# Slot-limit buffer ordering in the early groups of the edge-placement stage

A Trainium2 kernel in raw Bass, reviewed for correctness before it was run.

## The reference

~~~python
import numpy as np
import jax
import jax.numpy as jnp
def _softmax(x, axis=-1):
    return jax.nn.softmax(x, axis=axis)
def _gelu(x):
    return jax.nn.gelu(x, approximate=True)
def _silu(x):
    return jax.nn.silu(x)
def _sigmoid(x):
    return jax.nn.sigmoid(x)
def _layernorm(x, axis=-1, eps=1e-05):
    m = jnp.mean(x, axis=axis, keepdims=True)
    v = jnp.var(x, axis=axis, keepdims=True)
    return (x - m) / jnp.sqrt(v + eps)
def _scatter_add(tgt, idx, src, axis=0):
    return tgt.at[idx].add(src)
def _segment_sum(src, seg, n):
    return jax.ops.segment_sum(src, seg, n)
kernel_name = 'mk_gnn_preln_d1_gnn_r8_da88e5'
def setup_inputs(seed: int=0):
    np.random.seed(seed)
    _w = jnp.asarray
    def _rec_inputs():
        import jax
        import jax.numpy as jnp
        _gk = jax.random.key(seed)
        x = -0.000202 + 1 * jax.random.normal(jax.random.fold_in(_gk, 1), (12500, 128), jnp.float32)
        _s = jax.random.randint(jax.random.fold_in(_gk, 2), (200000,), 0, 12500, jnp.int32)
        _d = jax.random.randint(jax.random.fold_in(_gk, 3), (200000,), 0, 12500, jnp.int32)
        _loop = jnp.arange(12500, dtype=jnp.int32)
        src = jnp.concatenate([_s, _d, _loop])
        dst = jnp.concatenate([_d, _s, _loop])
        _o = jnp.argsort(dst, stable=True)
        src = src[_o]
        dst = dst[_o]
        edge_attr_64 = -5.3897e-05 + 0.999841 * jax.random.normal(jax.random.fold_in(_gk, 11), (412500, 64), jnp.float32)
        return (x, src, dst, edge_attr_64)
    x, src, dst, edge_attr_64 = _rec_inputs()
    def _L0_gnn_setup():
        import jax, jax.numpy as jnp
        import numpy as np
        N, E, D, DE, H = (6250, 50000, 128, 64, 8)
        EPS = 1e-05
        SLOPE = 0.2
        key = jax.random.key(seed)
        ks = jax.random.split(key, 16)
        def lin(k, fan_in, fan_out):
            return (jax.random.normal(k, (fan_in, fan_out), jnp.float32) / np.sqrt(fan_in)).astype(jnp.float32)
        return {'node_features': jax.random.normal(ks[0], (N, D), jnp.float32), 'edge_features': jax.random.normal(ks[1], (E, DE), jnp.float32), 'Wn': lin(ks[2], D, D), 'bn': jnp.zeros((D,), jnp.float32), 'Wq': lin(ks[3], D, D), 'bq': jnp.zeros((D,), jnp.float32), 'Wk': lin(ks[4], D, D), 'bk': jnp.zeros((D,), jnp.float32), 'Wv': lin(ks[5], D, D), 'bv': jnp.zeros((D,), jnp.float32), 'We': lin(ks[6], DE, D), 'be': jnp.zeros((D,), jnp.float32), 'A1': lin(ks[7], 3 * D, D), 'b1': jnp.zeros((D,), jnp.float32), 'A2': lin(ks[8], D, H), 'b2': jnp.zeros((H,), jnp.float32), 'gamma': jnp.ones((D,), jnp.float32), 'beta': jnp.zeros((D,), jnp.float32), 'edge_index': jax.random.randint(ks[9], (2, E), 0, N, dtype=jnp.int32)}
    _L0_gnn_all = _L0_gnn_setup()
    _L0_gnn_in = {k: v for k, v in _L0_gnn_all.items() if k in ('Wn', 'bn', 'Wq', 'bq', 'Wk', 'bk', 'Wv', 'bv', 'We', 'be', 'A1', 'b1', 'A2', 'b2', 'gamma', 'beta')}
    del _L0_gnn_all
    return {'x': x, 'src': src, 'dst': dst, 'edge_attr_64': edge_attr_64, 'L0_gnn_Wn': _L0_gnn_in['Wn'], 'L0_gnn_bn': _L0_gnn_in['bn'], 'L0_gnn_Wq': _L0_gnn_in['Wq'], 'L0_gnn_bq': _L0_gnn_in['bq'], 'L0_gnn_Wk': _L0_gnn_in['Wk'], 'L0_gnn_bk': _L0_gnn_in['bk'], 'L0_gnn_Wv': _L0_gnn_in['Wv'], 'L0_gnn_bv': _L0_gnn_in['bv'], 'L0_gnn_We': _L0_gnn_in['We'], 'L0_gnn_be': _L0_gnn_in['be'], 'L0_gnn_A1': _L0_gnn_in['A1'], 'L0_gnn_b1': _L0_gnn_in['b1'], 'L0_gnn_A2': _L0_gnn_in['A2'], 'L0_gnn_b2': _L0_gnn_in['b2'], 'L0_gnn_gamma': _L0_gnn_in['gamma'], 'L0_gnn_beta': _L0_gnn_in['beta']}
def reference(x, src, dst, edge_attr_64, L0_gnn_Wn, L0_gnn_bn, L0_gnn_Wq, L0_gnn_bq, L0_gnn_Wk, L0_gnn_bk, L0_gnn_Wv, L0_gnn_bv, L0_gnn_We, L0_gnn_be, L0_gnn_A1, L0_gnn_b1, L0_gnn_A2, L0_gnn_b2, L0_gnn_gamma, L0_gnn_beta):
    import jax
    import jax.numpy as jnp
    def _L0_gnn_ref(node_features, edge_features, Wn, bn, Wq, bq, Wk, bk, Wv, bv, We, be, A1, b1, A2, b2, gamma, beta, edge_index):
        import jax, jax.numpy as jnp
        import numpy as np
        N, E, D, DE, H = (6250, 50000, 128, 64, 8)
        EPS = 1e-05
        SLOPE = 0.2
        num_nodes = node_features.shape[0]
        h = node_features @ Wn + bn
        q = node_features @ Wq + bq
        k = node_features @ Wk + bk
        v = node_features @ Wv + bv
        eh = edge_features @ We + be
        src, tgt = (edge_index[0], edge_index[1])
        attn_in = jnp.concatenate([q[src], k[tgt], eh], axis=-1)
        hmid = jax.nn.leaky_relu(attn_in @ A1 + b1, SLOPE)
        scores = jax.nn.leaky_relu(hmid @ A2 + b2, SLOPE)
        w = jax.nn.softmax(scores.mean(axis=-1), axis=0)
        out = jax.ops.segment_sum(w[:, None] * v[tgt], src, num_segments=num_nodes)
        y = h + out
        mu = y.mean(axis=-1, keepdims=True)
        var = y.var(axis=-1, keepdims=True)
        return gamma * (y - mu) / jnp.sqrt(var + EPS) + beta
    edge_index = jnp.stack([src, dst])
    h = jnp.maximum(_layernorm(x, axis=-1), 0.0)
    x = x + _L0_gnn_ref(h, edge_attr_64, L0_gnn_Wn, L0_gnn_bn, L0_gnn_Wq, L0_gnn_bq, L0_gnn_Wk, L0_gnn_bk, L0_gnn_Wv, L0_gnn_bv, L0_gnn_We, L0_gnn_be, L0_gnn_A1, L0_gnn_b1, L0_gnn_A2, L0_gnn_b2, L0_gnn_gamma, L0_gnn_beta, edge_index)
    return x
_drawn_inputs = setup_inputs
def setup_inputs(seed=0):
    import zlib
    import numpy as np
    out = dict(_drawn_inputs(seed))
    spreads = {'L0_gnn_bn': (0.0, 0.1),
     'L0_gnn_bq': (0.0, 0.8),
     'L0_gnn_bk': (0.0, 0.8),
     'L0_gnn_bv': (0.0, 2.0),
     'L0_gnn_be': (0.0, 0.8),
     'L0_gnn_b1': (0.0, 0.8),
     'L0_gnn_b2': (0.0, 0.8),
     'L0_gnn_gamma': (1.0, 0.2),
     'L0_gnn_beta': (0.0, 0.1)}
    factors = {'edge_attr_64': 48.162,
     'L0_gnn_Wq': 54.797,
     'L0_gnn_Wk': 8.0,
     'L0_gnn_Wv': 64.0,
     'L0_gnn_We': 55.587,
     'L0_gnn_A1': 55.174,
     'L0_gnn_A2': 55.423}
    for name, (base, spread) in spreads.items():
        noise = np.random.default_rng([zlib.crc32(name.encode()), seed]).standard_normal(out[name].shape)
        drawn = base * np.exp(spread * noise) if base else spread * noise
        out[name] = jnp.asarray(drawn.astype(out[name].dtype))
    for name, factor in factors.items():
        out[name] = (out[name] * factor).astype(out[name].dtype)
    return out
~~~

## The kernel before

This version failed with a data race:

~~~text
RaceCondition: Single-core race (core 0)
WRITE(limit) without proper synchronization with prior op READ(limit) which is DVE instruction #488, but this WRITE is only synchronized with DVE instructions through #487.
Prior Instruction I-5616 : DVE TensorTensor wait:S[limit_ready]>=1 out=[dt.int32@slot_i_set:[[32, 128], [1, 8]]] in=[dt.float32@slot_f_set:[[32, 128], [1, 8]], dt.float32@limit_set:[[8, 128], [1, 8]]] op=AluOpType.min  update:S[slot_ready]++1
Current Instruction I-5621 : DVE TensorScalarPtr out=[dt.float32@limit_set:[[8, 128], [1, 8]]] in=[dt.bfloat16@bkt_all_set+8:[[3224, 128], [1, 8]], 2304, 1791] op0=AluOpType.mult reverse0=False op1=AluOpType.add reverse1=False apply_transpose=False is_tensor_scalar_addr=False is_scalar_tensor_tensor=False is_tensor_tensor_scan=False negate_second_output=False  update:S[limit_ready]++1
~~~

Parts that the change does not touch are left out, as marked.

~~~python
from contextlib import ExitStack
import concourse.bass as bass
from concourse import mybir
P = 128
PER = 8
GE = P * PER
UNROLL = 4
COPIES = 4
HALF = PER // 2
WIN = 64
EPS = 1e-5
SLOPE = 0.2
PIECES = 2
PART = 18
CHUNKS = PIECES * PART
UNIT = 4
UNITS = CHUNKS // UNIT
CAP = PART * P
FILLED = 14
TAIL = PART - FILLED
EARLY = 96
PAIR = 2 * UNITS
RING = 6
SEG = 64
AHEAD = 2
ALU = mybir.AluOpType
ACT = mybir.ActivationFunctionType
# ... lines 28 to 30 left out
AX_X = mybir.AxisListType.X
AX_XY = mybir.AxisListType.XY
RMAX = bass.bass_isa.ReduceOp.max
RADD = bass.bass_isa.ReduceOp.add
# ... lines 35 to 52 left out
def gnn_layer(nc, x, src, dst, edge, Wn, bn, Wq, bq, Wk, bk, Wv, bv, We, be, A1, b1, A2, b2,
              gamma, beta, out):
    N, D = x.shape
    E, DE = edge.shape
    H = A2.shape[1]
    assert D == P and DE == P // 2 and WIN + DE == P
    FULL = E // GE
    LAST = FULL
    NG = FULL + 1
    TAIL0 = E - GE
    AGAIN = FULL * GE - TAIL0
    TR = N // P
    NREM = N - TR * P
    NT = TR + 1
    NPAD = NT * P
    NBK = NT + 1
    ROWS = NBK * CAP
    RW = 272
    U0 = D + 1
    ZROWS = -(-(N + P) // P) * P
    CH = -(-NG // P)
    NU = NT * UNITS
    assert E % GE and N % P and NT % 2 == 0 and PAIR % RING == 0
    q_tab = nc.dram_tensor("q_tab", [NPAD, D], F32).ap()
    kv_tab = nc.dram_tensor("kv_tab", [NPAD, 2 * D], F32).ap()
    CUT = UNROLL * (NG // (PIECES * UNROLL)) + AHEAD
    slots_tab = [nc.dram_tensor(f"slots{h}", [ROWS, RW], F32).ap() for h in range(PIECES)]
    acc = [nc.dram_tensor(f"acc{r}", [ZROWS, D], F32).ap() for r in range(COPIES)]
# ... lines 81 to 85 left out
    with ExitStack() as ctx:
        def sb(name, shape, dt=F32):
            return ctx.enter_context(nc.sbuf_tensor(name, shape, dt))
        def sem(name):
            return ctx.enter_context(nc.semaphore(name))
# ... lines 91 to 117 left out
        NB = 4
        NSTEP = TR // NB
        assert TR % NB == 1
        with ExitStack() as st:
            def tmp(name, shape, dt=F32):
                return st.enter_context(nc.sbuf_tensor(name, shape, dt))
            def psum(name, shape):
                return st.enter_context(nc.psum_tensor(name, shape, F32))
# ... lines 126 to 183 left out
            N_FILLED = 13
            N_MADE = N_FILLED + 10
            N_READY = 12
            ON_DVE = NB - 1
            LOADS = 16
            FIRST_LOADS = 7
            LOOP_END = 16
# ... lines 191 to 491 left out
        LOOPS_END = UNROLL * (LAST // UNROLL)
# ... lines 493 to 496 left out
        with ExitStack() as st:
            def tmp(name, shape, dt=F32):
                return st.enter_context(nc.sbuf_tensor(name, shape, dt))
            def psum(name, shape):
                return st.enter_context(nc.psum_tensor(name, shape, F32))
# ... lines 502 to 542 left out
            slot_chain = sem("slot_chain")
            slot_ready = sem("slot_ready")
            limit_ready = sem("limit_ready")
            row_made = sem("row_made")
# ... lines 547 to 551 left out
            NSEG = -(-NG // SEG)
            with nc.Block() as block:
# ... lines 554 to 566 left out
                        sp.dma_start(slots_tab[h][bass.ds(t * CAP + FILLED * P, TAIL * P), :].rearrange("(p c) f -> p c f", p=P),
                                     no_row[:]).then_inc(emptied[h], 16)
                    def load_edges(s, u):
                        e0 = group_edges(s)
                        if at_least(s, UNROLL):
                            sp.wait_ge(edge_turned, s - (UNROLL - 1))
                            sp.sem_inc(passed, 1)
                        sp.dma_start(edges[:, u, :, :], edge[bass.ds(e0, GE), :].rearrange("(p j) f -> p j f", p=P)
                                     ).then_inc(edges_in[u], 16)
                    def load(s, u):
                        if in_group(s, AHEAD):
                            load_edges(s + AHEAD, (u + AHEAD) % UNROLL)
                        if at_least(s, UNROLL):
                            sp.wait_ge(row_made, s * HALF - (UNROLL - 1) * HALF)
                        sp.sem_inc(passed, 1)
                        row = sp.value_load(base_i[0:1, bass.ds(s, 1)], min_val=0, max_val=N - WIN)
                        sp.dma_start(win[WIN:P, u, 0, :], kv_tab[bass.ds(row, WIN), :]).then_inc(win_in[u], 16)
                        sp.dma_start(win[0:WIN, u, 1, :], kv_tab[bass.ds(row, WIN), :]).then_inc(win_in[u], 16)
                    flag = sp.value_load(local_i[0:1, 0:1], min_val=0, max_val=1)
                    with sp.If(flag):
                        load_indices(0)
                        load_edges(0, 0)
                        load_edges(1, 1)
                        def load_and_empty(s, u, h, first, n):
                            load(s, u)
                            for i in range(n):
                                empty((s - first) * n + i, h)
                        one_by_one(0, UNROLL, load)
                        looped(sp, 4, 8, load)
                        load_indices(1)
                        looped(sp, 8, 56, lambda s, u: load_and_empty(s, u, 0, 8, 2))
                        empty(TR - 1, 0)
                        looped(sp, 56, 72, load)
                        load_indices(2)
                        looped(sp, 72, 136, lambda s, u: load_and_empty(s, u, 1, 72, 1))
                        load_indices(3)
                        looped(sp, 136, 168, lambda s, u: load_and_empty(s, u, 1, 72, 1))
                        empty(TR - 1, 1)
                        looped(sp, 168, 200, load)
                        for c in range(4, NSEG):
                            load_indices(c)
                            looped(sp, SEG * (c - 1) + 8, SEG * c + 8 if c < NSEG - 1 else LOOPS_END, load)
                        one_by_one(LOOPS_END, NG, load)
                @block.gpsimd
                def _(pool):
                    def scatter(s, u, h):
                        pool.wait_ge(slot_ready, s + 1)
                        pool.wait_ge(lo_done, s + 1)
                        for k in range(0, HALF, 2):
                            pool.wait_ge(row_done, s * HALF + (k + 2))
                            pool.sem_inc(passed, 1)
                            for j in range(2 * k, 2 * k + 4):
                                pool.indirect_dma_start(slots_tab[h], bass.IndirectOffsetOnAxis(slot_i[:, u, j:j + 1], 0),
                                                        rows[:, u, j, :], None).then_inc(scattered[u], 16)
                    flag = pool.value_load(local_i[0:1, 0:1], min_val=0, max_val=1)
                    with pool.If(flag):
                        nc.gpsimd.memset(rows[:], 0.0).then_inc(padded, 1)
                        one_by_one(0, UNROLL, lambda s, u: scatter(s, u, 0))
                        looped(pool, UNROLL, EARLY, lambda s, u: scatter(s, u, 0))
                        pool.wait_ge(emptied[0], 16 * TR)
                        looped(pool, EARLY, CUT - AHEAD, lambda s, u: scatter(s, u, 0))
                        pool.wait_ge(emptied[1], 16 * TR)
                        one_by_one(CUT - AHEAD, CUT - AHEAD + UNROLL, lambda s, u: scatter(s, u, 0 if s < CUT else 1))
                        looped(pool, CUT - AHEAD + UNROLL, LOOPS_END, lambda s, u: scatter(s, u, 1))
                        one_by_one(LOOPS_END, NG, lambda s, u: scatter(s, u, 1))
                        for u in range(UNROLL):
                            pool.wait_ge(scattered[u], 16 * PER * ((NG + UNROLL - 1 - u) // UNROLL))
                @block.tensor
                def _(pe):
                    def turn(s, u):
                        pe.wait_ge(edges_in[u], count(s, u, 16))
                        if at_least(s, 1):
                            pe.wait_ge(feats_ready, s * 2)
                        for k in range(HALF):
                            last = pe.transpose(ps_e[:, k, :], edges[:, u, 2 * k:2 * k + 2, :].rearrange("p j f -> p (j f)"),
                                                ident[:])
                        last.then_inc(edge_turned, 1)
                    def spread(s, u):
                        pe.wait_ge(rel_ready, s + 1)
                        if at_least(s, 1):
                            pe.wait_ge(onehot_ready, s * 2)
                        for k in range(HALF):
                            for x, (p0, p1) in enumerate(((0, WIN), (WIN, P))):
                                last = pe.matmul(ps_rel[p0:p1, k, :],
                                                 rel[:, u, k, x:x + 1].to_broadcast([P, WIN]),
                                                 ident_b[:], start=True, stop=True)
                        last.then_inc(rel_spread, 1)
                    def rank(s, u):
                        pe.wait_ge(hot_ready, s + 1)
                        if at_least(s, 2):
                            pe.wait_ge(based, s - 1)
                        for j in range(PER):
                            pe.matmul(ps_rank[:, u % 2, 0:NBK], before_b[:], hot[:, u, j, :], start=(j == 0), stop=False,
                                      skip_group_check=True)
                        for j in range(PER):
                            last = pe.matmul(ps_rank[:, u % 2, NBK:2 * NBK], ones_b[:], hot[:, u, j, :], start=False,
                                             stop=(j == PER - 1), skip_group_check=True)
                        last.then_inc(rank_made, 1)
                    def prepare(s, u):
                        turn(s, u)
                        spread(s, u)
                        rank(s, u)
                    def make_rows(s, u, k):
                        if k == 0:
                            pe.wait_ge(feats_ready, s * 2 + 2)
                            pe.wait_ge(onehot_ready, s * 2 + 2)
                            pe.wait_ge(win_in[u], count(s, u, 32))
                        if at_least(s, 1):
                            pe.wait_ge(row_done, s * HALF - (HALF - 1 - k))
                        pe.matmul(ps_row[:, k, 0, :], even[:, u, k, :], win[:, u, 0, :], start=True, stop=True)
                        pe.matmul(ps_row[:, k, 1, :], odd[:, u, k, :], win[:, u, 1, :], start=True, stop=True
                                  ).then_inc(row_made, 1)
                    def step(s, u):
                        if in_group(s, AHEAD):
                            prepare(s + AHEAD, (u + AHEAD) % UNROLL)
                        for k in range(HALF):
                            make_rows(s, u, k)
                    flag = pe.value_load(local_i[0:1, 0:1], min_val=0, max_val=1)
                    with pe.If(flag):
                        for s in range(AHEAD):
                            prepare(s, s)
                        group_steps(pe, step)
                @block.scalar
                def _(act):
                    def copy_rel(s, u):
                        act.wait_ge(hot_ready, s + 1)
                        if at_least(s, UNROLL):
                            act.wait_ge(rel_spread, s - (UNROLL - 1))
                        nc.scalar.activation(rel[:, u, :, :], rel_all[:, bass.ds(s, 1), :, :].rearrange("p a k x -> p (a k) x"),
                                             ACT.Copy).then_inc(rel_ready, 1)
                    def copy_feats(s, u):
                        act.wait_ge(edge_turned, s + 1)
                        if at_least(s, UNROLL):
                            act.wait_ge(row_made, s * HALF - (UNROLL - 1) * HALF)
                        nc.scalar.activation(even[0:DE, u, :, :], ps_e[0:DE, :, :], ACT.Copy).then_inc(feats_ready, 1)
                        nc.scalar.activation(odd[WIN:P, u, :, :], ps_e[WIN:P, :, :], ACT.Copy).then_inc(feats_ready, 1)
                    def copy_rows(s, u):
                        if at_least(s, UNROLL):
                            act.wait_ge(scattered[u], count(s, u, 16 * PER, -UNROLL))
                        nc.scalar.activation(rows[:, u, :, D], src_all[:, bass.ds(s, 1), :].rearrange("p a j -> p (a j)"),
                                             ACT.Copy).then_inc(lo_done, 1)
                        for k in range(HALF):
                            act.wait_ge(row_made, s * HALF + (k + 1))
                            nc.scalar.activation(
                                rows[:, u, 2 * k:2 * k + 2, 0:2 * U0].rearrange("p j (a c) -> p j a c", a=2)[:, :, :, 0:D],
                                ps_row[:, k, :, :].rearrange("p j (a c) -> p j a c", a=2), ACT.Copy).then_inc(row_done, 1)
                    def step(s, u):
                        if in_group(s, AHEAD):
                            copy_feats(s + AHEAD, (u + AHEAD) % UNROLL)
                        if in_group(s, AHEAD + 1):
                            copy_rel(s + AHEAD + 1, (u + AHEAD + 1) % UNROLL)
                        copy_rows(s, u)
                    flag = act.value_load(local_i[0:1, 0:1], min_val=0, max_val=1)
                    with act.If(flag):
                        for s in range(AHEAD + 1):
                            copy_rel(s, s)
                        for s in range(AHEAD):
                            copy_feats(s, s)
                        act.wait_ge(padded, 1)
                        group_steps(act, step)
                @block.vector
                def _(dve):
                    def indices(c):
                        g0, g1 = SEG * c, min(SEG * (c + 1), NG)
                        n = g1 - g0
                        dve.wait_ge(index_in, 32 * (c + 1) if c < NSEG - 1 else 32 * c + 64)
                        pairs = dst_all[:, g0:g1, :].rearrange("p g (k x) -> p g k x", x=2)
                        base = base_neg[:, g0:g1].rearrange("p (g k) -> p g k", k=1).to_broadcast([P, n, HALF])
                        nc.vector.tensor_tensor(rel_all[:, g0:g1, :, 0], pairs[:, :, :, 1], base, ALU.add)
                        nc.vector.tensor_tensor(rel_all[:, g0:g1, :, 1], pairs[:, :, :, 0], base, ALU.add)
                        nc.vector.tensor_scalar(bkt_i[:, 0:n, :], src_all[:, g0:g1, :], 7, None, ALU.logical_shift_right
                                                ).then_inc(index_chain, 1)
                        dve.wait_ge(index_chain, 2 * c + 1)
                        nc.vector.tensor_scalar(src_all[:, g0:g1, :], src_all[:, g0:g1, :], P - 1, None, ALU.bitwise_and)
                        nc.vector.tensor_copy(bkt_all[:, g0:g1, :], bkt_i[:, 0:n, :]).then_inc(index_chain, 1)
                        dve.wait_ge(index_chain, 2 * c + 2)
                        if c == NSEG - 1:
                            nc.vector.tensor_tensor(bkt_all[:, LAST, :], bkt_all[:, LAST, :], dump[:], ALU.max
                                                    ).then_inc(index_chain, 1)
                            dve.wait_ge(index_chain, 2 * c + 3)
                    def one_hot(s, u):
                        dve.wait_ge(rel_spread, s + 1)
                        if at_least(s, UNROLL):
                            dve.wait_ge(row_made, s * HALF - (UNROLL - 1) * HALF)
                        nc.vector.tensor_scalar(even[WIN:P, u, :, :], ps_rel[WIN:P, :, :], part[WIN:P, 2:3], None,
                                                ALU.is_equal).then_inc(onehot_ready, 1)
                        nc.vector.tensor_scalar(odd[0:WIN, u, :, :], ps_rel[0:WIN, :, :], part[0:WIN, 2:3], None,
                                                ALU.is_equal).then_inc(onehot_ready, 1)
                    def buckets(s):
                        return bkt_all[:, bass.ds(s, 1), :].rearrange("p a j -> p (a j)")
                    def bucket(s, u):
                        nc.vector.tensor_tensor(hot[:, u, :, :],
                                                iota_f[:, 0:NBK].rearrange("p (a b) -> p a b", a=1).to_broadcast([P, PER, NBK]),
                                                buckets(s).rearrange("p (j o) -> p j o", o=1).to_broadcast([P, PER, NBK]),
                                                ALU.is_equal).then_inc(hot_ready, 1)
                    def compare(s, u):
                        nc.vector.tensor_tensor(alike[:], buckets(s).rearrange("p (j o) -> p j o", o=1).to_broadcast([P, PER, PER]),
                                                buckets(s).rearrange("p (o j) -> p o j", o=1).to_broadcast([P, PER, PER]),
                                                ALU.is_equal).then_inc(alike_ready, 1)
                    def last_free(s, u):
                        nc.vector.tensor_scalar(limit[:], buckets(s), float(CAP), float(FILLED * P - 1), ALU.mult, ALU.add
                                                ).then_inc(limit_ready, 1)
                    def pick(s, u):
                        dve.wait_ge(rank_made, s + 1)
                        if at_least(s, 1):
                            dve.wait_ge(based, s)
                        nc.vector.tensor_tensor(full[:], ps_rank[:, u % 2, 0:NBK], base[:], ALU.add).then_inc(full_ready, 1)
                        dve.wait_ge(alike_ready, s + 1)
                        nc.vector.tensor_tensor(held[:, :, NBK:NBK + PER], alike[:], lower[:], ALU.mult).then_inc(held_ready, 1)
                        dve.wait_ge(full_ready, s + 1)
                        nc.vector.tensor_tensor(held[:, :, 0:NBK], full[:].rearrange("p (a b) -> p a b", a=1).to_broadcast([P, PER, NBK]),
                                                hot[:, u, :, :], ALU.mult).then_inc(held_ready, 1)
                        nc.vector.tensor_tensor(base[:], base[:], ps_rank[:, u % 2, NBK:2 * NBK], ALU.add).then_inc(based, 1)
                        dve.wait_ge(held_ready, s * 2 + 2)
                        nc.vector.tensor_reduce(slot_f[:, u, :], held[:], AX_X, ALU.add).then_inc(slot_chain, 1)
                    def slots(s, u, early):
                        if at_least(s, UNROLL):
                            dve.wait_ge(scattered[u], count(s, u, 16 * PER, -UNROLL))
                        dve.wait_ge(slot_chain, s + 1)
                        if early:
                            dve.wait_ge(limit_ready, s + 1)
                            nc.vector.tensor_tensor(slot_i[:, u, :], slot_f[:, u, :], limit[:], ALU.min).then_inc(slot_ready, 1)
                            return
                        nc.vector.tensor_scalar(slot_i[:, u, :], slot_f[:, u, :], float(ROWS - 1), None, ALU.min
                                                ).then_inc(slot_ready, 1)
                    def count_early():
                        dve.wait_ge(based, EARLY + AHEAD)
                        nc.vector.tensor_tensor(cnt[:, :, 1], base[:], start_f[:], ALU.subtract).then_inc(early_seen, 1)
                        dve.wait_ge(early_seen, 1)
                        nc.vector.tensor_reduce(least[:, 3:4], cnt[:, 0:TR, 1], AX_X, ALU.max).then_inc(early_seen, 1)
                        dve.wait_ge(early_seen, 2)
                    def begin_piece(h):
                        nc.vector.tensor_copy(base[:], start_f[:]).then_inc(base_set, 1)
                        dve.wait_ge(base_set, h + 1)
                    def count_piece(h, groups):
                        dve.wait_ge(based, groups)
                        nc.vector.tensor_tensor(cnt[:, :, h], base[:], start_f[:], ALU.subtract).then_inc(ok_chain, 1)
                    def place(s, u, early):
                        one_hot(s, u)
                        compare(s, u)
                        if early:
                            last_free(s, u)
                        pick(s, u)
                        slots(s, u, early)
                    def step(s, u, early=False):
                        if in_group(s, AHEAD + 1):
                            bucket(s + AHEAD + 1, (u + AHEAD + 1) % UNROLL)
                        if in_group(s, AHEAD):
                            place(s + AHEAD, (u + AHEAD) % UNROLL, early)
                    flag = dve.value_load(local_i[0:1, 0:1], min_val=0, max_val=1)
                    with dve.If(flag):
                        indices(0)
                        begin_piece(0)
                        for s in range(AHEAD + 1):
                            bucket(s, s)
                        for s in range(AHEAD):
                            place(s, s, True)
                        early_step = lambda s, u: step(s, u, True)
                        one_by_one(0, UNROLL, early_step)
                        done = UNROLL
                        for c in range(1, NSEG):
                            there = SEG * (c - 1) + 32
                            if done < EARLY <= there:
                                looped(dve, done, EARLY, early_step)
                                count_early()
                                done = EARLY
                            if done < CUT - AHEAD <= there:
                                looped(dve, done, CUT - AHEAD, step)
                                count_piece(0, CUT)
                                begin_piece(1)
                                done = CUT - AHEAD
                            if done < there:
                                looped(dve, done, there, early_step if there <= EARLY else step)
                            indices(c)
                            done = there
                        looped(dve, done, LOOPS_END, step)
                        one_by_one(LOOPS_END, NG, step)
                        count_piece(1, NG)
                        dve.wait_ge(ok_chain, 2)
                        nc.vector.tensor_reduce(least[:, 0:1], cnt[:, 0:NT - 1, :], AX_XY, ALU.min).then_inc(ok_chain, 1)
                        nc.vector.tensor_reduce(least[:, 1:2], cnt[:], AX_XY, ALU.max).then_inc(ok_chain, 1)
                        dve.wait_ge(ok_chain, 4)
                        nc.vector.tensor_scalar(least[:, 2:3], least[:, 0:1], float(FILLED * P), None, ALU.is_ge
                                                ).then_inc(ok_chain, 1)
                        dve.wait_ge(ok_chain, 5)
                        nc.vector.scalar_tensor_tensor(least[:, 2:3], least[:, 3:4], float(FILLED * P), least[:, 2:3], ALU.is_le, ALU.mult
                                                       ).then_inc(ok_chain, 1)
                        dve.wait_ge(ok_chain, 6)
                        nc.vector.scalar_tensor_tensor(ok_i[:], least[:, 1:2], float(CAP), least[:, 2:3], ALU.is_le, ALU.mult
                                                       ).then_inc(ok_chain, 1)
                        dve.wait_ge(ok_chain, 7)
        def branches(eng, with_slots, with_gather):
            flag = eng.value_load(ok_i[0:1, 0:1], min_val=0, max_val=1)
            with eng.If(flag):
                with_slots()
            with eng.Else():
                with_gather()
        def unit_steps(eng, step):
            for k in range(PAIR):
                step(0, k)
            with eng.Fori(1, NT // 2 - 1) as i:
                for k in range(PAIR):
                    step(i, k)
            for k in range(PAIR):
                step(NT // 2 - 1, k)
            step(NT // 2, 0)
        def has(i, k):
            return (not known(i)) or 0 <= i * PAIR + k < NU
        def past(i, k):
            return (not known(i)) or i * PAIR + k >= 0
        def unit_at(i, k):
            return i + k // PAIR, k % PAIR
        def pieces_of(k):
            m = k % UNITS
            if (m + 1) * UNIT <= PART:
                return [(0, m * UNIT, 0, UNIT)]
            if m * UNIT >= PART:
                return [(1, m * UNIT - PART, 0, UNIT)]
            n = PART - m * UNIT
            return [(0, m * UNIT, 0, n), (1, 0, n, UNIT)]
        def ring_count(i, k, size):
            turn = [16 * len(pieces_of(r)) for r in range(k % size, PAIR, size)]
            return i * sum(turn) + sum(turn[:k // size + 1])
        with ExitStack() as st:
            def tmp(name, shape, dt=F32):
                return st.enter_context(nc.sbuf_tensor(name, shape, dt))
            def psum(name, shape):
                return st.enter_context(nc.psum_tensor(name, shape, F32))
            score = tmp("score", [P, NT * CHUNKS])
            weight = tmp("weight", [P, NT * CHUNKS])
            inside = tmp("inside", [P, NT * CHUNKS])
            top = tmp("top", [P, 1])
            top_all = tmp("top_all", [P, 1])
            shift = tmp("shift", [P, 1])
            total = tmp("total", [P, 1])
            total_all = tmp("total_all", [P, 1])
            inv = tmp("inv", [P, 1])
            u_rows = tmp("u_rows", [P, RING, UNIT, U0])
            lo_b = tmp("lo_b", [P, 3, UNIT], BF16)
            q_rows = tmp("q_rows", [P, 2, D])
            onehot = tmp("onehot", [P, 2, UNIT, P])
            low = tmp("low", [P, 2, UNIT, P])
            mid = tmp("mid", [P, 2, UNIT, P])
            head = tmp("head", [P, CHUNKS, H])
            head2 = tmp("head2", [P, CHUNKS, H])
            VRING = 9
            v_rows = tmp("v_rows", [P, VRING, UNIT, U0])
            spot = tmp("spot", [P, 2, UNIT, P])
            x_rows = tmp("x_rows", [P, 2, D])
            xb = tmp("xb", [P, 2, D])
            y_sb = tmp("y_sb", [P, D])
            y_stats = tmp("y_stats", [P, 6])
            y_mv = tmp("y_mv", [P, 2])
            y_std = tmp("y_std", [P, 1])
            y_rstd = tmp("y_rstd", [P, 1])
            y_g = tmp("y_g", [P, D])
            o_sb = tmp("o_sb", [P, 2, D])
            with ExitStack() as ps1:
                ps_lo = ps1.enter_context(nc.psum_tensor("ps_lo", [P, 2, UNIT, P], F32))
                ps_z = ps1.enter_context(nc.psum_tensor("ps_z", [P, 2, UNIT, P], F32))
                ps_s = ps1.enter_context(nc.psum_tensor("ps_s", [P, 2, 512], F32))
                ps_y = ps1.enter_context(nc.psum_tensor("ps_y", [P, 2, 512], F32))
        u_in = [sem(f"u_in{r}") for r in range(RING)]
        q_in = [sem("q_in0"), sem("q_in1")]
        lo_ready = sem("lo_ready")
        lo_spread = sem("lo_spread")
        one_ready = sem("one_ready")
        z_ready = sem("z_ready")
        low_ready = sem("low_ready")
        mid_ready = sem("mid_ready")
        s_ready = sem("s_ready")
        score_chain = sem("score_chain")
        mask_chain = sem("mask_chain")
        top_spread = sem("top_spread")
        shifted = sem("shifted")
        exp_ready = sem("exp_ready")
        sum_spread = sem("sum_spread")
        divisor = sem("divisor")
        v_in = [sem(f"v_in{r}") for r in range(VRING)]
        xr_in = [sem("xr_in0"), sem("xr_in1")]
        spot_ready = sem("spot_ready")
        y_made = sem("y_made")
        y_part = sem("y_part")
        y_chain = sem("y_chain")
        y_std_ready = sem("y_std_ready")
        xb_ready = sem("xb_ready")
        o_ready = sem("o_ready")
        o_out = [sem("o_out0"), sem("o_out1")]
        with ExitStack() as st:
            def tmp(name, shape, dt=F32):
                return st.enter_context(nc.sbuf_tensor(name, shape, dt))
            def psum(name, shape):
                return st.enter_context(nc.psum_tensor(name, shape, F32))
            zeros = tmp("zeros", [P, D])
            sl_score = tmp("sl_score", [P, NG * PER])
            sl_weight = tmp("sl_weight", [P, NG * PER])
            sl_top = tmp("sl_top", [P, 2])
            sl_shift = tmp("sl_shift", [P, 1])
            sl_total = tmp("sl_total", [P, 2])
            sl_inv = tmp("sl_inv", [P, 1])
            src_i = tmp("src_i", [P, UNROLL, PER], I32)
            dst_i = tmp("dst_i", [P, UNROLL, PER], I32)
            kv_rows = tmp("kv_rows", [P, UNROLL, PER, 2 * D])
            with ExitStack() as s1:
                def tmp1(name, shape, dt=F32):
                    return s1.enter_context(nc.sbuf_tensor(name, shape, dt))
# ... lines 973 to 979 left out
            with ExitStack() as s2:
                def tmp2(name, shape, dt=F32):
                    return s2.enter_context(nc.sbuf_tensor(name, shape, dt))
# ... lines 983 to 993 left out
            with ExitStack() as s3:
                def tmp3(name, shape, dt=F32):
                    return s3.enter_context(nc.sbuf_tensor(name, shape, dt))
# ... lines 997 to 1004 left out
            with ExitStack() as ps2:
                sp_z = ps2.enter_context(nc.psum_tensor("sp_z", [P, 2, PER, P], F32))
                sp_e = ps2.enter_context(nc.psum_tensor("sp_e", [P, HALF, P], F32))
                sp_s = ps2.enter_context(nc.psum_tensor("sp_s", [P, 512], F32))
            with ExitStack() as ps2:
                sp_src = ps2.enter_context(nc.psum_tensor("sp_src", [P, PER, P], F32))
                sp_x = ps2.enter_context(nc.psum_tensor("sp_x", [P, PER, P], F32))
# ... lines 1012 to 1620 left out
NAMES = ["x", "src", "dst", "edge_attr_64"] + ["L0_gnn_" + n for n in (
    "Wn", "bn", "Wq", "bq", "Wk", "bk", "Wv", "bv", "We", "be", "A1", "b1", "A2", "b2", "gamma", "beta")]
def kernel(**inputs):
# ... lines 1624 to 1628 left out
    for name in NAMES:
        a = np.ascontiguousarray(inputs[name])
        arrays[name + "_dram"] = a
        args.append(nc.dram_tensor(name + "_dram", a.shape, mybir.dt.from_np(a.dtype), kind="ExternalInput").ap())
    shape = arrays["x_dram"].shape
    args.append(nc.dram_tensor("out_dram", shape, F32, kind="ExternalOutput").ap())
# ... lines 1635 to 1638 left out
~~~

## The change

The first groups of edges are scattered before the tails of the slot tables have been emptied, so each of their slot numbers is capped at the last row of its bucket that the emptying never touches. That cap is computed per group into the single buffer `limit` and consumed by the `min` that writes `slot_i`. The change makes the Vector engine wait for the previous group's `slot_ready` before it recomputes `limit`, so that one buffer can serve every early group without a ring.

~~~diff
--- before.py
+++ after.py
@@ -763,8 +763,10 @@
                         nc.vector.tensor_tensor(alike[:], buckets(s).rearrange("p (j o) -> p j o", o=1).to_broadcast([P, PER, PER]),
                                                 buckets(s).rearrange("p (o j) -> p o j", o=1).to_broadcast([P, PER, PER]),
                                                 ALU.is_equal).then_inc(alike_ready, 1)
                     def last_free(s, u):
+                        if at_least(s, 1):
+                            dve.wait_ge(slot_ready, s)
                         nc.vector.tensor_scalar(limit[:], buckets(s), float(CAP), float(FILLED * P - 1), ALU.mult, ALU.add
                                                 ).then_inc(limit_ready, 1)
                     def pick(s, u):
                         dve.wait_ge(rank_made, s + 1)
~~~

## The check

The check is the build for the chip, then a run in the instruction-level simulator with its race detector on. The run must end, and the outputs must be finite and agree with the reference within bounds. The ways it can end:

A. it passes
B. a data race: two accesses to the same memory (SBUF, PSUM or DRAM) that nothing orders, a PSUM bank conflict among them
C. a semaphore race: a wait that different increments can meet, or an increment or clear that is not ordered with a wait and can change what the wait sees
D. deadlock or hang: instructions wait on each other for ever, whether the build finds the cycle, the simulator stops, or the run times out
E. NaN or inf turns up in an output or on the way
F. wrong values: finite, but they differ from the reference by more than the check allows
G. a read of memory that was never written or still holds another tile's data, or an access out of bounds
H. the build refuses the kernel: no space, an operand or instruction that the hardware rules do not allow, or a check of the builder such as low-precision accumulation
I. the chip stops the program with an error

## The review, before the run

**`limit`, the buffer the change is about.** `last_free(s)` writes it and the early `min` in `slots(s)` reads it. The read waits on `limit_ready >= s + 1`, and early groups 0..97 each add one, so the count is exact. The write now waits on `slot_ready >= s`. `slots(s-1)` brings `slot_ready` to exactly `s`, so the read of group s-1 has completed. For s = 0 there is no earlier reader, and `at_least(s, 1)` skips the wait. The reported race is closed.

**Deadlock from the new wait.** `slots(s-1)` stands earlier in the same in-order Vector stream and depends on nothing that `last_free(s)` produces. No cycle is added.

**Other single buffers in `place`.**
- `alike` and `held`: `pick(s)` waits `held_ready >= 2s+2`, and `slots(s)` waits `slot_chain >= s+1`. Both sets of reads are finished before the next writes.
- `full`: its reader is covered by the same `held_ready` wait.
- `base` inside `pick`: the read into `full` is followed by `full_ready >= s+1` before `base` is rewritten.
- `hot`, ring of 4: the previous use is covered by `rank_made` and `held_ready`.
- `slot_f`, ring of 4: later `slot_chain` waits cover its old reader.
- `slot_i`: `scattered[u]` is waited on before it is rewritten.

**Early boundary.** NG = 403, CUT = 202, TR = 97. The Vector stream runs early steps to s = 95, so it places groups 0..97, and `based` reaches 98 = EARLY + AHEAD. In `count_early`, the `early_seen >= 1` wait protects `base`, and the `early_seen >= 2` wait protects `cnt[:, :, 1]` and `least[:, 3:4]`.

**Emptying against early scatters.** Piece 0 is emptied by 48·2 + 1 = 97 DMAs and piece 1 by 64 + 32 + 1 = 97, which matches `16 * TR`. Early rows stop at `t*CAP + 1791` and emptied rows start at `t*CAP + 1792`, so they are disjoint if the detector follows real indirect addresses. About 1024 to 1200 edges per bucket arrive early, below 1792, so no clamp is expected. The Sync engine reaches step 55 well before Pool waits on `emptied[0]` at group 96.

**Index loads.** Segments are issued at steps 0, 8, 72, 136, 200, 264 and 328. Each is issued after the Vector engine has consumed the preceding segment, through the `row_made` waits, so `index_in` thresholds are not met by mixed increments.

**The place that deserves the least trust: the piece change at CUT - AHEAD = 200.** `count_piece(0, CUT)` issues `nc.vector.tensor_tensor(cnt[:, :, h], base[:], start_f[:], ALU.subtract).then_inc(ok_chain, 1)`. The next Vector instruction is `begin_piece(1)`: `nc.vector.tensor_copy(base[:], start_f[:]).then_inc(base_set, 1)`.

The first reads `base` and the second overwrites it, and no wait stands between them. `dve.wait_ge(based, groups)` comes before the read, and `dve.wait_ge(base_set, h + 1)` comes after the write. The first wait on `ok_chain` is at the very end, `dve.wait_ge(ok_chain, 2)`.

At the copy, the newest Vector completion observed is group 201's reduce, through `slot_chain >= 202`. The subtract is two instructions later, after the group's final `min`. This is the pattern that the detector reported for `limit`: a same-engine write after a read, known only "through #487" when the reader was #488. The earlier run stopped at group 1, so it says nothing about this point.

In its favour, the piece code may have run in an older version, and an in-order engine would probably give the right values. The detector's message nevertheless shows that it does not accept engine order alone for this hazard.

**Numerics.** Slot numbers are at most 99·2304 = 228096, exact in fp32. Bucket numbers up to 98 are exact in bf16. Nothing here changes values.

Chances: A 0.31, B 0.58, C 0.02, D 0.03, E 0.01, F 0.02, G 0.01, H 0.01, I 0.01

Forecast: B

## The result

The version failed with a data race.

~~~text
RaceCondition: Single-core race (core 0)
WRITE(base) without proper synchronization with prior op READ(base) which is DVE instruction #2612, but this WRITE is only synchronized with DVE instructions through #2610.
Prior Instruction I-6448 : DVE TensorTensor wait:S[based]>=202 out=[dt.float32@cnt_set:[[198, 128], [2, 99]]] in=[dt.float32@base_set:[[99, 128], [1, 99]], dt.float32@start_f_set:[[99, 128], [1, 99]]] op=AluOpType.subtract  update:S[ok_chain]++1
Current Instruction I-6449 : DVE TensorCopy out=[dt.float32@base_set:[[99, 128], [1, 99]]] in=[dt.float32@start_f_set:[[99, 128], [1, 99]]]  update:S[base_set]++1
~~~

## The repair

A later version passed the same check. Against the failing version:

~~~diff
--- before.py
+++ after.py
@@ -792,18 +792,20 @@
                         nc.vector.tensor_scalar(slot_i[:, u, :], slot_f[:, u, :], float(ROWS - 1), None, ALU.min
                                                 ).then_inc(slot_ready, 1)
                     def count_early():
                         dve.wait_ge(based, EARLY + AHEAD)
                         nc.vector.tensor_tensor(cnt[:, :, 1], base[:], start_f[:], ALU.subtract).then_inc(early_seen, 1)
                         dve.wait_ge(early_seen, 1)
                         nc.vector.tensor_reduce(least[:, 3:4], cnt[:, 0:TR, 1], AX_X, ALU.max).then_inc(early_seen, 1)
                         dve.wait_ge(early_seen, 2)
                     def begin_piece(h):
+                        if h:
+                            dve.wait_ge(ok_chain, h)
                         nc.vector.tensor_copy(base[:], start_f[:]).then_inc(base_set, 1)
                         dve.wait_ge(base_set, h + 1)
                     def count_piece(h, groups):
                         dve.wait_ge(based, groups)
                         nc.vector.tensor_tensor(cnt[:, :, h], base[:], start_f[:], ALU.subtract).then_inc(ok_chain, 1)
                     def place(s, u, early):
                         one_hot(s, u)
                         compare(s, u)
                         if early:
~~~

## Why

**The lines.** The fault is at the change from the first piece of the slot tables to the second, outside the changed lines. The Vector stream runs `count_piece(0, CUT)` and then `begin_piece(1)`. The first issues `nc.vector.tensor_tensor(cnt[:, :, h], base[:], start_f[:], ALU.subtract).then_inc(ok_chain, 1)`, which reads `base`. The next Vector instruction is `nc.vector.tensor_copy(base[:], start_f[:]).then_inc(base_set, 1)`, which overwrites `base`.

No wait lies between the two. `dve.wait_ge(based, groups)` precedes the read and covers only the earlier updates of `base`. `dve.wait_ge(base_set, h + 1)` follows the write. The subtract's own semaphore, `ok_chain`, is first waited on at the end of the stage, by `dve.wait_ge(ok_chain, 2)`.

**The numbers in the message.** NG is 403, so CUT is 4·50 + 2 = 202, which matches `wait:S[based]>=202`. The first message puts the `min` of group 0 at #488. Counting from there:

- Placing group 1 takes 10 instructions, ending at #498.
- The 96 early steps take 11 each, a running count of 1554 (`indices(1)` runs among them and is counted below).
- `count_early` takes 2, a running count of 1556.
- Steps 96 to 199 take 10 each, which is 1040.
- `indices(1)`, `indices(2)` and `indices(3)` take 5 each, which is 15.

The total is 2611, the final `min` of group 201. The subtract is therefore #2612, as reported, and the copy follows it. The reduce of group 201 is #2610. It is the newest Vector instruction whose completion had been waited on, through `slot_chain >= 202` in `slots`. That explains "only synchronized with DVE instructions through #2610".

This is the same kind of hazard as in the first message: a write after a read on one engine, with no semaphore showing that the read is complete.

**The change under review.** Waiting on `slot_ready >= s` before `limit` is rewritten did its work. The run passed the point of the first message and all the early groups, and reported nothing more on `limit`. The change neither caused nor touched the race on `base`. The earlier run ended before reaching it.

**The repair.** In `begin_piece`, `if h:` with `dve.wait_ge(ok_chain, h)` makes the second piece wait for `ok_chain >= 1`. In the printed code the only increment of `ok_chain` before that point is the one from `count_piece(0, CUT)`, so the wait means that the subtract has completed. The copy cannot then overtake the read.

The wait is a real ordering between the two accesses. It cannot deadlock, because the subtract stands earlier in the same stream. For h = 0 nothing has read `base` yet, so skipping the wait is right. No other line of the diff changes, and the version with it passed the check.

**Not settled.** No run shows whether the unordered pair ever produced a wrong count, since the detector stopped the program at the copy.

## On a chip

Harm on a chip is not shown. The Trainium skill's page "VectorE: DVE Perf Modes" reports measured stale data for an unsynchronised read after a write on the Vector engine, and says that the pipeline drain between operations is not a visibility fence, but it gives no measurement for a write after a read such as this one. By the code, if the copy did overtake the read, affected entries of `cnt[:, :, 0]` would become `start_f` minus itself, which is zero; for buckets 0 to 96 that fails the `FILLED * P` test and clears `ok_i` in the affected partitions, and `branches`, which reads `ok_i[0:1, 0:1]`, would take `with_gather` if partition 0 were among them.

## The review in hindsight

The review named the cause and chose the right letter. The deciding step was to leave the changed lines and follow the Vector stream to the piece change at step 200. There it placed the read of `base` in `count_piece` beside the write in `begin_piece` and asked which wait stood between them. It found `based` before the read, `base_set` after the write, and `ok_chain` waited on only at the end.

It also worked out what the detector would know at the copy: "the newest Vector completion observed is group 201's reduce, through `slot_chain >= 202`", with the subtract two instructions later. The message gives exactly that, #2610 against #2612.

It took the detector's rule from the first message, which rejected a write after a read on one engine, and noted that the earlier run had stopped too soon to clear this place.

One remark rested on nothing printed: "the piece code may have run in an older version". A firmer sign was in the code. `count_early` reads `base` in the same way and then waits on `early_seen >= 1` before anything rewrites it, while `count_piece` has no such wait.

## What to carry to other kernels

When a detector stops at the first unordered pair, fixing that pair says nothing about code the run had not reached, so search the rest of the same stream for the same pattern. For every single buffer that one engine both reads and rewrites, name the last reader and find, before the write, a wait that covers it (such as one on the semaphore that it or a later compute instruction of that engine raises) or an explicit drain. Transitions between phases, where a buffer is read one last time and then reset, need that check as much as the loop body does.
